# A change to a kernel

A Trainium2 kernel in raw Bass. Each change is traced through the code before it is run; then its result is given, and at the end why.

## The inputs

The reference program's inputs, by name, type and shape:

~~~text
L0_attn_x: float32 [8, 512, 128]
L0_attn_ln_g: float32 [128]
L0_attn_ln_b: float32 [128]
L0_attn_Wq: float32 [128, 128]
L0_attn_bq: float32 [128]
L0_attn_Wk: float32 [128, 128]
L0_attn_bk: float32 [128]
L0_attn_Wv: float32 [128, 128]
L0_attn_bv: float32 [128]
L0_attn_Wp: float32 [128, 128]
L0_attn_Wo: float32 [128, 128]
L0_attn_bo: float32 [128]
L0_attn_u_bias: float32 [16, 8]
L0_attn_v_bias: float32 [16, 8]
L0_ffn_rW: float32 [128, 8]
L0_ffn_rb: float32 [8]
L0_ffn_W1: float32 [8, 128, 512]
L0_ffn_b1: float32 [8, 512]
L0_ffn_W2: float32 [8, 512, 128]
L0_ffn_b2: float32 [8, 128]
L0_ffn_sW1: float32 [2, 128, 512]
L0_ffn_sb1: float32 [2, 512]
L0_ffn_sW2: float32 [2, 512, 128]
L0_ffn_sb2: float32 [2, 128]
L0_c: float32 [8, 128]
L0_wmod: float32 [128, 768]
L1_attn_Wq: float32 [128, 128]
L1_attn_Wk: float32 [128, 128]
L1_attn_Wv: float32 [128, 128]
L1_attn_Wo: float32 [128, 128]
L1_attn_lq1: float32 [8]
L1_attn_lk1: float32 [8]
L1_attn_lq2: float32 [8]
L1_attn_lk2: float32 [8]
L1_ffn_router_w: float32 [8, 128]
L1_ffn_router_b: float32 [8]
L1_ffn_w1: float32 [8, 128, 512]
L1_ffn_b1: float32 [8, 512]
L1_ffn_w2: float32 [8, 512, 128]
L1_ffn_b2: float32 [8, 128]
L1_ffn_gamma: float32 [128]
L1_ffn_beta: float32 [128]
L1_c: float32 [8, 128]
L1_wmod: float32 [128, 768]
~~~

## The kernel

This version passes the check below. Parts that the changes do not touch are left out, as marked.

~~~python
import math
from contextlib import ExitStack
import concourse.bass as bass
from concourse import mybir
F32 = mybir.dt.float32
BF16 = mybir.dt.bfloat16
ALU = mybir.AluOpType
ACT = mybir.ActivationFunctionType
AX_X = mybir.AxisListType.X
P = 128
B = 8
S = 512
D = 128
NB = S // P
HG = 4
GH = 4
DH = 8
NG = B * HG
# ... lines 19 to 23 left out
HID = 512
HC = HID // P
NE = 8
NSH = 2
# ... lines 28 to 36 left out
def build(nc, a, out):
    with ExitStack() as ctx:
        def sb(name, shape, dt=F32, scope=ctx):
            return scope.enter_context(nc.sbuf_tensor(name, shape, dt))
        def sem(name):
            return ctx.enter_context(nc.semaphore(name))
# ... lines 43 to 47 left out
        ws_d = dram("ws_d", [HG, KC, GH * 2 * P], BF16)
# ... lines 49 to 69 left out
        tie_low = sb("tie_low", [P, NE * NE])
# ... lines 71 to 78 left out
        rows = sb("rows", [1, P + NE])
        lam_in = sb("lam_in", [1, 4 * DH])
        up_hi, up_lo = sb("up_hi", [P, NE + NSH, HID], BF16), sb("up_lo", [P, NE + NSH, HID], BF16)
        down_hi, down_lo = sb("down_hi", [P, NE + NSH, HC, D], BF16), sb("down_lo", [P, NE + NSH, HC, D], BF16)
        up_b = sb("up_b", [P, NE + NSH + 1, HC])
        up1_w = sb("up1_w", [P, HID])
        down1_w = sb("down1_w", [P, HC, D])
        router_w = sb("router_w", [P, NE])
        down_b = sb("down_b", [NE, D])
        down_b2 = sb("down_b2", [NE, D])
        eps_col = sb("eps_col", [P, 1])
        ones_col = sb("ones_col", [P, 1])
# ... lines 91 to 94 left out
        lam_cols = sb("lam_cols", [P, 4])
        silu_a = sb("silu_a", [P, 2 * B])
        silu_b = sb("silu_b", [P, 2 * B])
        mod_sb = sb("mod_sb", [P, 2, B, 6])
        gate_t = sb("gate_t", [P, 2 * B * 2])
        gate_s = sb("gate_s", [P, 2 * B * 2])
        lam_t = sb("lam_t", [1, 8 + 2 * DH])
        bank = [ctx.enter_context(nc.psum_tensor(n, [P, S], F32))
                for n in ("exp0", "exp1", "expdiag0", "expdiag1", "max0", "max1", "maxdiag", "outsum")]
        exp_bank, expdiag_bank, max_bank = bank[0:2], bank[2:4], bank[4:6]
        maxdiag_bank, out_bank = bank[6], bank[7]
        phase_done = sem("phase_done")
        def barrier(eng, k):
            eng.drain().then_inc(phase_done, 1)
            eng.wait_ge(phase_done, 5 * (k + 1))
        block = ctx.enter_context(nc.Block())
        load_const = sem("load_const")
        load_ffn = sem("load_ffn")
# ... lines 113 to 124 stand in the diff
        wp_part = [sb(f"wp_part{i}", [P, 2 * P], BF16, setup_scope) for i in range(3)]
        wpt = sb("wpt", [P, 2 * P], F32, setup_scope)
        wmod = sb("wmod", [P, 2, 6 * P], F32, setup_scope)
# ... lines 128 to 136 stand in the diff
                       (ones_row[:, :], a["c_ones"]), (rot_cos[:, :], a["c_cos"]), (rot_sin[:, :], a["c_sin"]),
                       (pe_f[:, :], a["c_pe"]), (vec[:, :], a["vec"]), (w0[:, :], a["w0"]), (wpt[:, :], a["wpt"]),
                       (w1w[:, :], a["w1w"]), (rows[:, :], a["rows"]), (wmod[:, :, :], a["wmod"]),
                       (ct[:, :, :], a["ct"]), (lam_in[:, :], a["lam_in"])]
        ffn_loads = [(up_w[:, :, :], a["up_w"]), (down_w[:, :, :, :], a["down_w"]), (up_b[:, :, :], a["up_b"]),
                     (up1_w[:, :], a["up1_w"]), (down1_w[:, :, :], a["down1_w"]),
                     (router_w[:, :], a["router_w"]), (down_b[:, :], a["down_b"])]
        col = {n: vec[:, i:i + 1] for i, n in enumerate(VEC)}
        def sat(steps, name):
            return steps.index(name) + 1
        def setup_sp(sp):
            for dst, src in const_loads:
                sp.dma_start(dst, src).then_inc(load_const, 16)
            for dst, src in ffn_loads:
                sp.dma_start(dst, src).then_inc(load_ffn, 16)
            sp.wait_ge(setup_dve, sat(S_DVE, "gate"))
            for layer in range(2):
                sp.dma_start(mod_d[layer].rearrange("b p m -> p b m"), mod_sb[:, layer]).then_inc(setup_store, 16)
            sp.wait_ge(setup_dve, sat(S_DVE, "wp3"))
            for slot in range(PARTS):
                for hg in range(HG):
# ... lines 158 to 164 stand in the diff
            vec_e.memset(ones_col[:, :], 1.0).then_inc(setup_dve, 1)
            v.wait_ge(load_const, 16 * len(const_loads))
            vec_e.tensor_tensor(qu_bias[:, :], col["bq"], col["u"], ALU.add).then_inc(setup_dve, 1)
            vec_e.tensor_tensor(qv_bias[:, :], col["bq"], col["v"], ALU.add).then_inc(setup_dve, 1)
            vec_e.tensor_tensor(sh_bias[:, :], col["sb2a"], col["sb2b"], ALU.add).then_inc(setup_dve, 1)
            vec_e.tensor_copy(identb[:, :], ident[:, :]).then_inc(setup_dve, 1)
            vec_e.tensor_copy(masks[:, :], masks_f[:, :]).then_inc(setup_dve, 1)
            vec_e.tensor_copy(pe_hi[:, :], pe_f[:, :]).then_inc(setup_dve, 1)
            v.wait_ge(setup_dve, sat(S_DVE, "pe_hi"))
            vec_e.tensor_tensor(pe_lo[:, :], pe_f[:, :], pe_hi[:, :], ALU.subtract).then_inc(setup_dve, 1)
            v.wait_ge(setup_act, sat(S_ACT, "silu_exp"))
            vec_e.tensor_scalar(silu_b[:, :], silu_a[:, :], 1.0, None, ALU.add).then_inc(setup_dve, 1)
            v.wait_ge(setup_dve, sat(S_DVE, "silu_1p"))
            vec_e.reciprocal(silu_a[:, :], silu_b[:, :]).then_inc(setup_dve, 1)
            v.wait_ge(setup_dve, sat(S_DVE, "silu_r"))
            vec_e.tensor_tensor(silu_b[:, :], silu_a[:, :], ct[:, :, :].rearrange("p l b -> p (l b)"),
                                ALU.mult).then_inc(setup_dve, 1)
            v.wait_ge(setup_pe, sat(S_PE, "mods"))
            vec_e.tensor_copy(mod_sb[:, :, :, :],
                              bank[0][:, 0:2 * 6 * B].rearrange("p (l m b) -> p l b m", l=2, m=6)
                              ).then_inc(setup_dve, 1)
            v.wait_ge(setup_dve, sat(S_DVE, "mods"))
            for m in (CA, CB):
                vec_e.tensor_scalar(mod_sb[:, :, :, m], mod_sb[:, :, :, m], 1.0, None, ALU.add).then_inc(setup_dve, 1)
# ... lines 189 to 191 left out
            vec_e.tensor_scalar(g_t, gates, 0.0, 2.0, ALU.is_ge, ALU.mult).then_inc(setup_dve, 1)
            vec_e.scalar_tensor_tensor(out=g_s, in0=gates, scalar=-1.0, in1=gates, op0=ALU.mult,
                                       op1=ALU.max).then_inc(setup_dve, 1)
            v.wait_ge(setup_dve, sat(S_DVE, "abs"))
            vec_e.tensor_scalar(g_s, g_s, 0.25, None, ALU.max).then_inc(setup_dve, 1)
            v.wait_ge(setup_dve, sat(S_DVE, "mag"))
            vec_e.scalar_tensor_tensor(out=gates, in0=g_t, scalar=-1.0, in1=g_s, op0=ALU.add,
                                       op1=ALU.mult).then_inc(setup_dve, 1)
            for i in range(2):
                vec_e.tensor_tensor(lam_t[:, 8 + i * DH:8 + (i + 1) * DH], lam_in[:, 2 * i * DH:(2 * i + 1) * DH],
                                    lam_in[:, (2 * i + 1) * DH:(2 * i + 2) * DH], ALU.mult).then_inc(setup_dve, 1)
            for i in range(2):
                v.wait_ge(setup_dve, sat(S_DVE, f"lam_p{i + 1}"))
                vec_e.tensor_reduce(lam_t[:, i:i + 1], lam_t[:, 8 + i * DH:8 + (i + 1) * DH], AX_X,
                                    ALU.add).then_inc(setup_dve, 1)
            v.wait_ge(setup_act, sat(S_ACT, "lam_e2"))
            vec_e.tensor_tensor(lam_t[:, 4:5], lam_t[:, 3:4], lam_t[:, 2:3], ALU.subtract).then_inc(setup_dve, 1)
            v.wait_ge(setup_dve, sat(S_DVE, "lam_d"))
            vec_e.tensor_scalar(lam_t[:, 5:6], lam_t[:, 4:5], -LAMBDA_INIT, None, ALU.add).then_inc(setup_dve, 1)
            def lam(i, n=1):
                return lam_t[:, i:i + n]
            v.wait_ge(setup_dve, sat(S_DVE, "lam_o"))
            vec_e.scalar_tensor_tensor(out=lam(6), in0=lam(5), scalar=-1.0, in1=lam(5), op0=ALU.mult,
                                       op1=ALU.max).then_inc(setup_dve, 1)
            v.wait_ge(setup_dve, sat(S_DVE, "lam_abs"))
            vec_e.tensor_scalar(lam(6), lam(6), 1.0, None, ALU.max).then_inc(setup_dve, 1)
            v.wait_ge(setup_dve, sat(S_DVE, "lam_max"))
            vec_e.reciprocal(lam_out[:, 0:1], lam(6)).then_inc(setup_dve, 1)
            v.wait_ge(setup_dve, sat(S_DVE, "lam_s"))
            vec_e.tensor_tensor(lam(7), lam_out[:, 0:1], lam_out[:, 0:1], ALU.mult).then_inc(setup_dve, 1)
            vec_e.tensor_tensor(lam_out[:, 1:2], lam_out[:, 0:1], lam(5), ALU.mult).then_inc(setup_dve, 1)
            v.wait_ge(setup_dve, sat(S_DVE, "lam_sq"))
            vec_e.tensor_scalar(lam_out[:, 2:3], lam(7), SQUARE_SUM_LIMIT / 16, None, ALU.mult).then_inc(setup_dve, 1)
            vec_e.tensor_scalar(lam_out[:, 3:4], lam(7), EPS, 1e-19, ALU.mult, ALU.max).then_inc(setup_dve, 1)
            v.wait_ge(setup_pe, sat(S_PE, "lam"))
            vec_e.tensor_copy(lam_cols[:, :], bank[1][:, 0:4]).then_inc(setup_dve, 1)
            src = wpt
            for i in range(3):
                vec_e.tensor_copy(wp_part[i][:, :], src[:, :]).then_inc(setup_dve, 1)
                if i < 2:
                    v.wait_ge(setup_dve, sat(S_DVE, f"wp{i + 1}"))
# ... lines 233 to 248 stand in the diff
                                 scale=-1.0).then_inc(setup_act, 1)
# ... lines 250 to 259 stand in the diff
            for layer in range(2):
                for m in range(6):
                    c0 = (layer * 6 + m) * B
                    mm = nc.tensor.matmul(bank[0][:, c0:c0 + B], wmod[:, layer, m * P:(m + 1) * P],
                                          silu_b[:, layer * B:(layer + 1) * B], start=True, stop=True)
            mm.then_inc(setup_pe, 1)
            pe.wait_ge(setup_dve, sat(S_DVE, "lam_eps"))
            nc.tensor.matmul(bank[1][:, 0:4], ones_row[:, :], lam_out[:, :], start=True, stop=True).then_inc(setup_pe, 1)
        heads_scope = ExitStack()
        qs = [sb(f"qs{i}", [KM + 1, GH, S], BF16, heads_scope) for i in range(2)]
        ks = [sb(f"ks{i}", [KM + 1, GH, S], BF16, heads_scope) for i in range(2)]
        qvs = [sb(f"qvs{i}", [KC, GH, S], BF16, heads_scope) for i in range(2)]
        wps = [sb(f"wps{i}", [KC, GH, 2 * P], BF16, heads_scope) for i in range(2)]
        val = [sb(f"val{i}", [P, NB, GH, 32], F32, heads_scope) for i in range(2)]
        a_hi = [sb(f"a_hi{i}", [P, GH, AW], BF16, heads_scope) for i in range(2)]
# ... lines 275 to 285 left out
        heads_scope.close()
# ... lines 287 to 294 left out
        def one(ap, b):
            return ap[b] if isinstance(b, int) else ap[bass.ds(b, 1)].squeeze(0)
        def groups(ap, b):
            return ap[HG * b:HG * (b + 1)] if isinstance(b, int) else ap[bass.ds(HG * b, HG)]
# ... lines 299 to 304 left out
        class Count:
            def __init__(self, name):
                self.sem, self.credit = sem(name), CREDIT
                counts.append(self)
            def at(self, value):
                return value + self.credit
# ... lines 311 to 314 left out
            def at(self, step, b):
                return self.credit * (b + 1) + self.steps.index(step) + 1
        class Layernorm:
# ... lines 318 to 341 left out
            def center(self, v, tag, b, src, pe_steps, dve_steps):
                v.wait_ge(pe_steps.sem, pe_steps.at(f"{tag}_mean", b))
                nc.vector.tensor_tensor(self.centered[:, :], src[:, :], self.stat[:, :], ALU.subtract).then_inc(dve_steps.sem, 1)
            def norm(self, v, tag, b, act_steps, dve_steps):
                v.wait_ge(act_steps.sem, act_steps.at(f"{tag}_rstd", b))
                nc.vector.tensor_tensor(self.normed[:, :], self.centered[:, :], self.rstd[:, :], ALU.mult).then_inc(dve_steps.sem, 1)
            def affine(self, v, tag, b, dst, mul, add, dve_steps):
                v.wait_ge(dve_steps.sem, dve_steps.at(f"{tag}_norm", b))
                nc.vector.tensor_scalar(dst[:, :], self.normed[:, :], mul, add, ALU.mult, ALU.add).then_inc(dve_steps.sem, 1)
        ln0 = Layernorm("ln0_", bank[6])
        ln1 = Layernorm("ln1_", bank[7])
        def split_part(queue, eng, i, src, parts, remainder, steps, tag, b):
            if i:
                src = remainder
                queue.wait_ge(steps.sem, steps.at(f"{tag}_r{i}", b))
            eng.tensor_tensor(parts[i][:, :], src[:, :], ones_col[:, :].broadcast_to([P, S]), ALU.mult).then_inc(steps.sem, 1)
            if i < 2:
                queue.wait_ge(steps.sem, steps.at(f"{tag}_{i + 1}", b))
                eng.tensor_tensor(remainder[:, :], src[:, :], parts[i][:, :], ALU.subtract).then_inc(steps.sem, 1)
        def split(queue, eng, src, parts, remainder, steps, tag, b):
            for i in range(3):
                split_part(queue, eng, i, src, parts, remainder, steps, tag, b)
        SPLIT = ("1", "r1", "2", "r2", "3")
        def elements(t, stages):
# ... lines 366 to 381 stand in the diff
        p0_dve = Steps("p0_dve", "x_t", "a_center", "a_norm", "a_mod")
        p1_dve = Steps("p1_dve", "b_center", "b_norm", "b_mod")
        p0_act, p1_act = Steps("p0_act", "a_square", "a_log", "a_rstd"), Steps("p1_act", "b_square", "b_log", "b_rstd")
        p0_pe, p1_pe = Steps("p0_pe", "x_t", "a_mean", "a_var"), Steps("p1_pe", "b_mean", "b_var")
        p2_dve = Steps("p2_dve", "qu", "qv", "k", "edge_prod", *(f"qu_{i}" for i in SPLIT), *(f"k_{i}" for i in SPLIT))
        p2_act = Steps("p2_act", "v_t", "v_x", "edge")
        p2_pe = Steps("p2_pe", "q", "k", "v_t", "v_x", "edge")
        p2_pool = Steps("p2_pool", *(f"qv_{i}" for i in SPLIT))
        stack_dmas = 16 * PARTS
        x_v = a["x"].rearrange("b (t p) d -> b p t d", p=P)
        def proj_sp(sp):
            def load_x(b):
                sp.wait_ge(p0_pe.sem, p0_pe.at("x_t", b - 1))
                sp.dma_start(x_tok[:, :, :], one(x_v, b)).then_inc(x_loaded.sem, 16)
            def load_mod(b):
                sp.wait_ge(p0_dve.sem, p0_dve.at("a_mod", b - 1))
                sp.dma_start(modv[:, :], one(mod_d[0], b)).then_inc(mod_loaded.sem, 16)
            def store_x(b):
                sp.wait_ge(p0_dve.sem, p0_dve.at("x_t", b))
                sp.dma_start(one(xt_d, b), xt[:, :]).then_inc(xt_stored.sem, 16)
            def stage2(b):
                sp.wait_ge(p2_act.sem, p2_act.at("v_x", b))
                sp.dma_start(one(vt_d, b), vt[:, :]).then_inc(v_stored.sem, 16)
                sp.dma_start(groups(vx_d, b).rearrange("g p n -> p g n"), vx[:, :].rearrange("p g t h d -> p g (t h d)")
                             ).then_inc(v_stored.sem, 16)
                sp.wait_ge(p2_act.sem, p2_act.at("edge", b))
                sp.dma_start(one(ed_d, b), edge[:, :]).then_inc(edge_stored.sem, 16)
# ... lines 409 to 411 left out
                store_stack(sp, qv_d, b, part_qv, Q_PARTS, qv_stored.sem)
                sp.wait_ge(p2_dve.sem, p2_dve.at("k_3", b))
                store_stack(sp, ks_d, b, part_k, K_PARTS, k_stored.sem)
            def body(adaln_of, _, project_of):
                if adaln_of is not None:
                    load_mod(adaln_of)
                    store_x(adaln_of)
                    if not isinstance(adaln_of, int) or adaln_of + 1 < B:
# ... lines 420 to 424 left out
            for t in range(PROJ_STAGES - 1):
                body(*elements(t, PROJ_STAGES))
            with sp.Fori(PROJ_STAGES - 1, B - 1) as t:
                body(*elements(t, PROJ_STAGES))
            for t in range(B - 1, B + PROJ_STAGES - 1):
                body(*elements(t, PROJ_STAGES))
# ... lines 431 to 433 left out
        def proj_v(v):
# ... lines 435 to 445 left out
            def biases(b):
                v.wait_ge(p2_pe.sem, p2_pe.at("q", b))
                ve.tensor_scalar(qu[:, :], bank[0][:, :], qu_bias[:, :], None, ALU.add).then_inc(p2_dve.sem, 1)
                v.wait_ge(p2_pool.sem, p2_pool.at("qv_3", b - 1))
                ve.tensor_scalar(qv[:, :], bank[0][:, :], qv_bias[:, :], None, ALU.add).then_inc(p2_dve.sem, 1)
                v.wait_ge(p2_pe.sem, p2_pe.at("k", b))
                ve.tensor_scalar(kt[:, :], bank[1][:, :], col["bk"], None, ALU.add).then_inc(p2_dve.sem, 1)
                v.wait_ge(p2_dve.sem, p2_dve.at("k", b))
                v.wait_ge(p2_pe.sem, p2_pe.at("edge", b - 1))
                ve.tensor_tensor(edge_prod[:, 0:S - 1], qu[:, 0:S - 1], kt[:, 1:S], ALU.mult).then_inc(p2_dve.sem, 1)
# ... lines 456 to 480 left out
                if adaln_of is not None:
                    a_modulate(adaln_of)
                if project_of is not None:
                    for i in range(3):
                        k_part(i, project_of)
            ve.memset(vx[:, :, :, :, :], 0.0).then_inc(p_init, 1)
            v.wait_ge(p_init, 1)
            ve.memset(vx[:, :, :, :, DH:2 * DH], 1.0).then_inc(p_init, 1)
            ve.memset(edge_prod[:, S - 1:S], 0.0).then_inc(p_init, 1)
            ve.memset(edge[:, S - 1:S], BIG).then_inc(p_init, 1)
            for t in range(PROJ_STAGES - 1):
                body(*elements(t, PROJ_STAGES))
            with v.Fori(PROJ_STAGES - 1, B) as t:
                body(*elements(t, PROJ_STAGES))
# ... lines 495 to 501 stand in the diff
        def proj_a(act):
            def values(b):
                act.wait_ge(v_stored.sem, v_stored.at(32 * b))
                act.wait_ge(p2_pe.sem, p2_pe.at("v_t", b))
                nc.scalar.activation(vt[:, :], bank[2][:, :], ACT.Identity, bias=col["bv"]).then_inc(p2_act.sem, 1)
                act.wait_ge(p2_pe.sem, p2_pe.at("v_x", b))
                for t in range(NB):
                    last = nc.scalar.copy(vx[:, :, t, :, 0:DH],
                                          bank[3][:, t * P:(t + 1) * P].rearrange("p (g h d) -> p g h d", g=HG, h=GH))
                last.then_inc(p2_act.sem, 1)
            def edges(b):
                act.wait_ge(edge_stored.sem, edge_stored.at(16 * b))
                act.wait_ge(p2_pe.sem, p2_pe.at("edge", b))
                nc.scalar.copy(edge[:, 0:S - 1], bank[5][:, 0:S - 1]).then_inc(p2_act.sem, 1)
# ... lines 516 to 532 left out
            for t in range(PROJ_STAGES - 1):
                body(*elements(t, PROJ_STAGES))
            with act.Fori(PROJ_STAGES - 1, B) as t:
                body(*elements(t, PROJ_STAGES))
            for t in range(B, B + PROJ_STAGES - 1):
                body(*elements(t, PROJ_STAGES))
        def proj_t(pe):
            def turn(b):
                pe.wait_ge(x_loaded.sem, x_loaded.at(16 * (b + 1)))
                pe.wait_ge(p0_dve.sem, p0_dve.at("x_t", b - 1))
                for t in range(NB):
                    mm = nc.tensor.transpose(bank[4][:, t * P:(t + 1) * P], x_tok[:, t, :], ident[:, :])
# ... lines 545 to 565 left out
            def edges(b):
                pe.wait_ge(p2_dve.sem, p2_dve.at("edge_prod", b))
                pe.wait_ge(p2_act.sem, p2_act.at("edge", b - 1))
                nc.tensor.matmul(bank[5][:, :], head_ones[:, :], edge_prod[:, :], start=True, stop=True
# ... lines 570 to 587 left out
            for t in range(PROJ_STAGES - 1):
                body(*elements(t, PROJ_STAGES))
            with pe.Fori(PROJ_STAGES - 1, B) as t:
                body(*elements(t, PROJ_STAGES))
            for t in range(B, B + PROJ_STAGES - 1):
                body(*elements(t, PROJ_STAGES))
        def layer0_heads():
# ... lines 595 to 631 left out
            def load_pos(sp, g, r, par):
                sp.dma_start(qvs[par][:, :, :].rearrange("k h n -> k (h n)"), one(qv_d, g)).then_inc(pos_loaded[par].sem, 16)
                sp.dma_start(wps[par][:, :, :].rearrange("k h n -> k (h n)"),
                             one(ws_d, g % HG)).then_inc(pos_loaded[par].sem, 16)
            def load_qk(sp, g, par):
                sp.dma_start(qs[par][0:KC].rearrange("k h n -> k (h n)"), one(qs_d, g)).then_inc(qk_loaded[par].sem, 16)
                sp.dma_start(ks[par][0:KC].rearrange("k h n -> k (h n)"), one(ks_d, g)).then_inc(qk_loaded[par].sem, 16)
            def load_val(sp, g, par):
                sp.dma_start(val[par][:, :, :, :].rearrange("p t h d -> p (t h d)"), one(vx_d, g)).then_inc(val_loaded[par].sem, 16)
            def send_max(sp, g, par):
# ... lines 642 to 644 left out
                sp.dma_start(one(nm_d, g), neg_max[0:P:32, :]).then_inc(neg_max_sent.sem, 16)
            def sp_group(sp, g, par, nxt):
                if nxt is not None:
# ... lines 648 to 650 left out
                    if not (isinstance(gn, int) and gn + 1 >= NG):
# ... lines 652 to 658 left out
            def store(sp, g):
                if isinstance(g, int) and g < 0:
                    return
                sp.wait_ge(out_copied.sem, out_copied.at(g + 1))
                sp.dma_start(one(o_d, g).rearrange("r h n -> h r n"), out_sb[:, :]).then_inc(out_stored.sem, 16)
# ... lines 664 to 724 left out
            def pe_exp(pe, g, par, jb, h):
# ... lines 726 to 738 left out
                if jb:
                    position(dst[:, 0:j0], 0, slice(1, j0 + 1))
                    nc.tensor.matmul(dst[:, j0 - 1:j0], identb[:, :], corner_t, start=False, stop=False, skip_group_check=True)
                position(dst[:, j0:S], S, slice(j0, S))
# ... lines 743 to 748 left out
                position(dia, 0, slice(j0 + 1, j0 + P + 1))
# ... lines 750 to 772 left out
            def pe_group(pe, g, r, par, nxt):
                for s in range(16):
# ... lines 775 to 777 left out
                    if s == 1 and not (isinstance(g, int) and g == 0):
# ... lines 779 to 795 left out
            def dve_rotations(v, n):
                for h in range(GH):
                    for k, (dst, table) in enumerate(((rot_c, rot_cos), (rot_s, rot_sin))):
# ... lines 799 to 801 left out
                        nc.vector.tensor_tensor(dst[h % 2][:, :], max_bank[k][:, :], table[:, :],
                                                ALU.mult).then_inc(max_used.sem, 1)
            def dve_maxima(v, n):
# ... lines 805 to 819 left out
                nc.vector.tensor_scalar(neg_max[:, :], maxdiag_bank[:, :], -1.0, None, ALU.mult).then_inc(neg_max_ready.sem, 1)
            def dve_out(v, g):
                if isinstance(g, int) and g < 0:
# ... lines 823 to 845 left out
            def pool_prepare(g, n, par):
                for h in range(GH):
                    step = 3 * (GH * n + h)
                    g.wait_ge(max_used.sem, max_used.at(n_max * n + 2 * h + 2))
                    nc.gpsimd.tensor_tensor(a_full[h % 2][:, :], rot_c[h % 2][:, :], rot_s[h % 2][:, :],
                                            ALU.add).then_inc(a_steps.sem, 1)
                    if h == 0:
                        g.wait_ge(exp_ready.sem, exp_ready.at(16 * (n - 1) + 1))
                    nc.gpsimd.tensor_tensor(a_hi[par][:, h, 0:S], rot_c[h % 2][:, :], rot_s[h % 2][:, :],
                                            ALU.add).then_inc(a_steps.sem, 1)
                    g.wait_ge(a_steps.sem, a_steps.at(step + 2))
                    nc.gpsimd.tensor_tensor(a_lo[par][:, h, 0:S], a_full[h % 2][:, :], a_hi[par][:, h, 0:S],
                                            ALU.subtract).then_inc(a_steps.sem, 1)
# ... lines 859 to 881 left out
        ffn_scope = ExitStack()
# ... lines 883 to 893 left out
        logits = fsb("logits", [P, NB, NE])
        top = fsb("top", [P, NB])
        cmp_gt, cmp_eq = fsb("cmp_gt", [P, NB, NE, NE]), fsb("cmp_eq", [P, NB, NE, NE])
        rank, raw = fsb("rank", [P, NB, NE]), fsb("raw", [P, NB, NE])
        raw_sum = fsb("raw_sum", [P, NB])
        w_tok = fsb("w_tok", [P, NB, NE])
        w_t, w_kept = fsb("w_t", [NE, S]), fsb("w_kept", [NE, S])
        w_all = fsb("w_all", [P, NE, S])
        hid = [fsb(f"hid{i}", [P, HC, S]) for i in range(2)]
        hid_hi = [fsb(f"hid_hi{i}", [P, HC, S], BF16) for i in range(2)]
        hid_lo = [fsb(f"hid_lo{i}", [P, HC, S], BF16) for i in range(2)]
        term = [fsb(f"term{i}", [P, S]) for i in range(2)]
        moe = fsb("moe", [P, S])
        vx1 = fsb("vx1", [P, HG, NB, GH, 32])
        ffn_scope.close()
        w_d = dram("w_d", [B, NE, S])
        EXPERTS = [NE + i for i in range(NSH)] + list(range(NE))
# ... lines 911 to 935 left out
        merge_dmas = 16 * (5 + HG)
# ... lines 937 to 943 left out
        def ffn_sp(sp):
            def loads(b):
# ... lines 946 to 949 left out
                for hg in range(HG):
                    sp.dma_start(negm[32 * hg:32 * hg + 32, :], groups(nm_d, b)[hg].unsqueeze(0).broadcast_to([DH, GH, S])
                                 ).then_inc(merge_loaded.sem, 16)
                sp.dma_start(edge_in[:, :], one(ed_d, b)).then_inc(merge_loaded.sem, 16)
                sp.dma_start(v_next[:, 0:S - 1], one(vt_d, b)[:, 1:S]).then_inc(merge_loaded.sem, 16)
                sp.dma_start(xt[:, :], one(xt_d, b)).then_inc(merge_loaded.sem, 16)
                sp.wait_ge(f1_dve.sem, f1_dve.at("keep_mod", b - 1))
                sp.dma_start(modv[:, :], one(mod_d[0], b)).then_inc(mod0_loaded.sem, 16)
            def send_weights(b):
                sp.wait_ge(f1_dve.sem, f1_dve.at("w_t", b))
                sp.dma_start(one(w_d, b), w_t[:, :]).then_inc(w_sent.sem, 16)
            def spread_weights(b):
                sp.wait_ge(w_sent.sem, w_sent.at(16 * (b + 1)))
                sp.wait_ge(f2_dve.sem, f2_dve.at("x2", b - 1))
                sp.dma_start(w_all[:, :, :], one(w_d, b).partition_broadcast(P)).then_inc(w_spread.sem, 16)
            def load_mod1(b):
                sp.wait_ge(f3_dve.sem, f3_dve.at("d_mod", b - 1))
                sp.dma_start(modn[:, :], one(mod_d[1], b)).then_inc(mod1_loaded.sem, 16)
            def store_x2(b):
                sp.wait_ge(f2_dve.sem, f2_dve.at("x2", b))
                sp.dma_start(one(x1t_d, b), x2[:, :]).then_inc(x2_stored.sem, 16)
# ... lines 971 to 999 left out
        def ffn_v(v):
            ve = nc.vector
            def merge(b):
                v.wait_ge(merge_loaded.sem, merge_loaded.at(merge_dmas * (b + 1)))
                ve.scalar_tensor_tensor(out=new_max[:, :], in0=negm[:, :], scalar=-1.0, in1=edge_in[:, :],
                                        op0=ALU.mult, op1=ALU.max).then_inc(f1_dve.sem, 1)
                v.wait_ge(f1_dve.sem, f1_dve.at("new_max", b))
                ve.scalar_tensor_tensor(out=arg[:, 0, :], in0=negm[:, :], scalar=-1.0, in1=new_max[:, :],
                                        op0=ALU.mult, op1=ALU.subtract).then_inc(f1_dve.sem, 1)
                ve.tensor_tensor(arg[:, 1, :], edge_in[:, :], new_max[:, :], ALU.subtract).then_inc(f1_dve.sem, 1)
            def merged(b):
                v.wait_ge(f1_act.sem, f1_act.at("w_b", b))
                ve.tensor_tensor(num[:, :], num[:, :], wgt[:, 0, :], ALU.mult).then_inc(f1_dve.sem, 1)
                ve.tensor_tensor(head[:, :], v_next[:, :], wgt[:, 1, :], ALU.mult).then_inc(f1_dve.sem, 1)
                v.wait_ge(f1_dve.sem, f1_dve.at("v_b", b))
                ve.tensor_tensor(num[:, :], num[:, :], head[:, :], ALU.add).then_inc(f1_dve.sem, 1)
# ... lines 1016 to 1018 left out
                ve.tensor_tensor(head[:, :], num[:, :], new_max[:, :], ALU.mult).then_inc(f1_dve.sem, 1)
            def residual1(b):
                v.wait_ge(f1_pe.sem, f1_pe.at("attn", b))
                v.wait_ge(mod0_loaded.sem, mod0_loaded.at(16 * (b + 1)))
                ve.tensor_scalar(new_max[:, :], bank[6][:, :], col["bo"], modv[:, GA:GA + 1], ALU.add,
                                 ALU.mult).then_inc(f1_dve.sem, 1)
                v.wait_ge(f1_dve.sem, f1_dve.at("attn", b))
                ve.tensor_tensor(x1[:, :], xt[:, :], new_max[:, :], ALU.add).then_inc(f1_dve.sem, 1)
# ... lines 1027 to 1029 left out
            def router(b):
                v.wait_ge(f1_pe.sem, f1_pe.at("router", b))
                ve.tensor_copy(logits[:, :, :].rearrange("p t e -> p (t e)"), bank[6][:, 0:NB * NE]).then_inc(f1_dve.sem, 1)
# ... lines 1033 to 1035 left out
                ve.tensor_tensor(raw[:, :, :], logits[:, :, :], top[:, :].unsqueeze(2).broadcast_to([P, NB, NE]),
                                 ALU.subtract).then_inc(f1_dve.sem, 1)
                other = logits[:, :, :].unsqueeze(2).broadcast_to([P, NB, NE, NE])
                this = logits[:, :, :].unsqueeze(3).broadcast_to([P, NB, NE, NE])
# ... lines 1040 to 1044 left out
                ve.tensor_tensor(eq_v, eq_v, tie_low[:, :].unsqueeze(1).broadcast_to([P, NB, NE * NE]),
                                 ALU.mult).then_inc(f1_dve.sem, 1)
                v.wait_ge(f1_dve.sem, f1_dve.at("tie", b))
                ve.tensor_tensor(gt_v, gt_v, eq_v, ALU.add).then_inc(f1_dve.sem, 1)
                v.wait_ge(f1_dve.sem, f1_dve.at("cmp", b))
                ve.tensor_reduce(rank[:, :, :], cmp_gt[:, :, :, :], AX_X, ALU.add).then_inc(f1_dve.sem, 1)
# ... lines 1051 to 1054 left out
                ve.tensor_tensor(w_tok[:, :, :], raw[:, :, :], rank[:, :, :], ALU.mult).then_inc(f1_dve.sem, 1)
                v.wait_ge(f1_dve.sem, f1_dve.at("raw", b))
                ve.tensor_reduce(raw_sum[:, :], w_tok[:, :, :], AX_X, ALU.add).then_inc(f1_dve.sem, 1)
# ... lines 1058 to 1060 left out
                ve.tensor_tensor(w_tok[:, :, :], w_tok[:, :, :], top[:, :].unsqueeze(2).broadcast_to([P, NB, NE]),
                                 ALU.mult).then_inc(f1_dve.sem, 1)
            def weights(b):
                v.wait_ge(f1_pe.sem, f1_pe.at("w_t", b))
                v.wait_ge(w_sent.sem, w_sent.at(16 * b))
                ve.tensor_copy(w_t[:, :], bank[6][0:NE, :]).then_inc(f1_dve.sem, 1)
# ... lines 1067 to 1072 left out
            def split_h(b):
                v.wait_ge(up_ready.sem, up_ready.at(NX * HC * b))
                ve.tensor_copy(h_hi[:, :], ht[:, :]).then_inc(f1_dve.sem, 1)
                v.wait_ge(f1_dve.sem, f1_dve.at("h_hi", b))
                ve.tensor_tensor(h_lo[:, :], ht[:, :], h_hi[:, :], ALU.subtract).then_inc(f1_dve.sem, 1)
            def split_hidden(b, i):
                v.wait_ge(down_done.sem, down_done.at(NX * b + i - 1))
                for c in range(HC):
                    v.wait_ge(gelu_done.sem, gelu_done.at(NX * HC * b + HC * i + c + 1))
                    ve.tensor_copy(hid_hi[i % 2][:, c, :], hid[i % 2][:, c, :]).then_inc(hid_split_v.sem, 1)
                    if c % 2:
                        v.wait_ge(hid_split_v.sem, hid_split_v.at(6 * (NX * b + i) + (2 if c == 1 else 5)))
                        ve.tensor_tensor(hid_lo[i % 2][:, c, :], hid[i % 2][:, c, :], hid_hi[i % 2][:, c, :],
                                         ALU.subtract).then_inc(hid_split_v.sem, 1)
            def shared(b):
                v.wait_ge(down_done.sem, down_done.at(NX * b + NSH))
                v.wait_ge(summed.sem, summed.at(NE * b))
                v.wait_ge(f2_dve.sem, f2_dve.at("x2", b - 1))
                ve.tensor_scalar(moe[:, :], bank[4][:, :], sh_bias[:, :], 1.0 / NSH, ALU.add, ALU.mult).then_inc(f2_dve.sem, 1)
            def weigh(b, i):
                if i == NSH:
                    v.wait_ge(w_spread.sem, w_spread.at(16 * (b + 1)))
                v.wait_ge(down_done.sem, down_done.at(NX * b + i + 1))
                v.wait_ge(summed.sem, summed.at(NE * b + i - NSH - 1))
                ve.tensor_tensor(term[i % 2][:, :], bank[4 + i % 2][:, :], w_all[:, EXPERTS[i], :],
                                 ALU.mult).then_inc(weighted.sem, 1)
            def residual2(b):
                v.wait_ge(summed.sem, summed.at(NE * (b + 1)))
                v.wait_ge(x2_stored.sem, x2_stored.at(16 * b))
                ve.scalar_tensor_tensor(out=x2[:, :], in0=moe[:, :], scalar=mod_kept[:, GB:GB + 1], in1=x1_kept[:, :],
                                        op0=ALU.mult, op1=ALU.add).then_inc(f2_dve.sem, 1)
# ... lines 1104 to 1128 left out
            def both(b, ahead, behind):
# ... lines 1130 to 1136 left out
                for i in range(NSH, NX):
# ... lines 1138 to 1155 left out
                    if i > NSH:
# ... lines 1157 to 1175 left out
        def ffn_pool(g):
            def den_merge(b):
                g.wait_ge(f1_act.sem, f1_act.at("w_b", b))
                nc.gpsimd.tensor_tensor(den[:, :], den[:, :], wgt[:, 0, :], ALU.mult).then_inc(f1_pool.sem, 1)
                g.wait_ge(f1_pool.sem, f1_pool.at("d_a", b))
                nc.gpsimd.tensor_tensor(den[:, :], den[:, :], wgt[:, 1, :], ALU.add).then_inc(f1_pool.sem, 1)
            def split_hidden(b, i):
                for c in (0, 2):
                    g.wait_ge(hid_split_v.sem, hid_split_v.at(6 * (NX * b + i) + (1 if c == 0 else 4)))
                    nc.gpsimd.tensor_tensor(hid_lo[i % 2][:, c, :], hid[i % 2][:, c, :], hid_hi[i % 2][:, c, :],
                                            ALU.subtract).then_inc(hid_split_g.sem, 1)
            def add(b, i):
                if i == NSH:
                    g.wait_ge(f2_dve.sem, f2_dve.at("shared", b))
                g.wait_ge(weighted.sem, weighted.at(NE * b + i - NSH + 1))
                g.wait_ge(summed.sem, summed.at(NE * b + i - NSH))
                nc.gpsimd.tensor_tensor(moe[:, :], moe[:, :], term[i % 2][:, :], ALU.add).then_inc(summed.sem, 1)
# ... lines 1193 to 1196 left out
            def both(b, ahead, behind):
                for i in range(NX):
# ... lines 1199 to 1201 left out
                    if i > NSH:
                        add(b, i - 1)
                    if i == 5 and behind is not None:
                        split_k(behind)
                add(b, NX - 1)
            three_stages(g, den_merge, split_k, both)
        def ffn_a(act):
            def merge(b):
                for i, name in enumerate(("arg_a", "arg_b")):
# ... lines 1211 to 1215 left out
            def gelu(b, i):
                act.wait_ge(down_done.sem, down_done.at(NX * b + i - 1))
                for c in range(HC):
                    act.wait_ge(up_ready.sem, up_ready.at(NX * HC * b + HC * i + c + 1))
                    nc.scalar.activation(hid[i % 2][:, c, :], bank[c][:, :], ACT.Gelu,
                                         bias=up_b[:, EXPERTS[i], c:c + 1]).then_inc(gelu_done.sem, 1)
            def values(b):
                act.wait_ge(f3_pe.sem, f3_pe.at("v_x", b))
                act.wait_ge(v1_stored.sem, v1_stored.at(16 * b))
                for t in range(NB):
                    src = bank[7][:, t * P:(t + 1) * P].rearrange("p (g h d) -> p g h d", g=HG, h=2)
                    for x in range(2):
                        last_copy = nc.scalar.copy(vx1[:, :, t, x:GH:2, 0:2 * DH], src)
# ... lines 1229 to 1257 left out
        def ffn_t(pe):
            def up(b, i):
                for c in range(HC):
                    pe.wait_ge(gelu_done.sem, gelu_done.at(NX * HC * b + HC * i + c - 3))
                    w = slice(c * P, (c + 1) * P)
                    nc.tensor.matmul(bank[c][:, :], up_hi[:, EXPERTS[i], w], h_hi[:, :], start=True, stop=False)
                    nc.tensor.matmul(bank[c][:, :], up_lo[:, EXPERTS[i], w], h_hi[:, :], start=False, stop=False)
                    nc.tensor.matmul(bank[c][:, :], up_hi[:, EXPERTS[i], w], h_lo[:, :], start=False, stop=True
                                     ).then_inc(up_ready.sem, 1)
            def down(b, i):
                is_shared = i < NSH
                out_ap = bank[4 if is_shared else 4 + i % 2][:, :]
                if i >= NSH + 1:
                    pe.wait_ge(weighted.sem, weighted.at(NE * b + i - NSH - 1))
                if i == NSH:
                    pe.wait_ge(f2_dve.sem, f2_dve.at("shared", b))
                if i == 0:
                    pe.wait_ge(weighted.sem, weighted.at(NE * b))
                if i == 1:
                    pe.wait_ge(f1_dve.sem, f1_dve.at("keep_w", b))
                    nc.tensor.matmul(out_ap, down_b2[:, :], w_kept[:, :], start=False, stop=False)
                e = NX * b + i
                for c in range(HC):
# ... lines 1281 to 1283 left out
                    hi, lo = hid_hi[i % 2][:, c, :], hid_lo[i % 2][:, c, :]
                    w_hi, w_lo = down_hi[:, EXPERTS[i], c, :], down_lo[:, EXPERTS[i], c, :]
                    nc.tensor.matmul(out_ap, w_hi, hi, start=(c == 0 and i != 1), stop=False)
                    nc.tensor.matmul(out_ap, w_lo, hi, start=False, stop=False)
                    mm = nc.tensor.matmul(out_ap, w_hi, lo, start=False, stop=(c == HC - 1 and i != 0))
# ... lines 1289 to 1295 left out
            def router(b):
                pe.wait_ge(f1_dve.sem, f1_dve.at("c_mod", b))
                for t in range(NB):
                    nc.tensor.matmul(bank[6][:, t * NE:(t + 1) * NE], ht[:, t * P:(t + 1) * P], router_w[:, :],
                                     start=True, stop=False)
                    mm = nc.tensor.matmul(bank[6][:, t * NE:(t + 1) * NE], ones_row[:, :], rows[:, P:P + NE],
                                          start=False, stop=True)
                mm.then_inc(f1_pe.sem, 1)
            def turn_weights(b):
                pe.wait_ge(f1_dve.sem, f1_dve.at("w_tok", b))
                for t in range(NB):
                    mm = nc.tensor.transpose(bank[6][0:NE, t * P:(t + 1) * P], w_tok[:, t, :], ident[:, :])
# ... lines 1308 to 1368 left out
        h1_scope = ExitStack()
# ... lines 1370 to 1377 left out
        h1_scope.close()
# ... lines 1379 to 1393 left out
        def following(g, k, r):
            if isinstance(g, int) and g + 1 >= NG:
                return None
            return g + 1, (k + 1) % H1_BUFS, r + (k + 1) // H1_BUFS
        def h1_sp(sp):
            def load(g, k):
                for dst, src in ((q_h1, qs1_d), (k_h1, ks1_d)):
                    sp.dma_start(dst[k][0:KC].rearrange("k h n -> k (h n)"), one(src, g)).then_inc(h1_loaded[k].sem, 16)
                sp.dma_start(val_h1[k][:, :, :, :].rearrange("p t h d -> p (t h d)"), one(vx1_d, g)).then_inc(h1_loaded[k].sem, 16)
            def group(g, k, r):
                sp.wait_ge(h1_copied.sem, h1_copied.at(g + 1))
                sp.dma_start(one(o1_d, g), out_sb1[:, :]).then_inc(h1_stored.sem, 16)
                if not isinstance(g, int):
# ... lines 1407 to 1484 left out
        def h1_v(v):
# ... lines 1486 to 1492 left out
            def negatives(n, k):
# ... lines 1494 to 1497 left out
                ve.tensor_scalar(neg_max1[KM:KM + GH, :], bank[6][KM:KM + GH, :], -1.0, None,
                                 ALU.mult).then_inc(h1_negated.sem, 1)
                v.wait_ge(h1_negated.sem, h1_negated.at(n + 1))
                v.wait_ge(h1_exp_ready.sem, h1_exp_ready.at(UNITS * (n - 1) + 1))
                ve.tensor_copy(q_h1[k][KM:KM + GH, :, :], neg_max1[KM:KM + GH, :].unsqueeze(1).broadcast_to([GH, GH, S])
# ... lines 1503 to 1522 left out
            for k in range(H1_BUFS):
                for h in range(GH):
                    ve.tensor_copy(k_h1[k][KM:KM + GH, h, :],
                                   identb[KM:KM + GH, KM + h:KM + h + 1].broadcast_to([GH, S])).then_inc(h1_init, 1)
# ... lines 1527 to 1580 left out
        def tail_sp(sp):
# ... lines 1582 to 1588 left out
            def load_residual(b):
                sp.wait_ge(t2_dve.sem, t2_dve.at("x3", b - 1))
                sp.dma_start(xt[:, :], one(x1t_d, b)).then_inc(x1_loaded.sem, 16)
                sp.wait_ge(t2_dve.sem, t2_dve.at("e_mod", b - 1))
                sp.dma_start(modt[:, :], one(mod_d[1], b)).then_inc(modt_loaded.sem, 16)
            def load_gate(b):
                sp.wait_ge(t4_dve.sem, t4_dve.at("x4", b - 1))
                sp.dma_start(modt_out[:, :], one(mod_d[1], b)).then_inc(modt_out_loaded.sem, 16)
            def store(b):
                sp.wait_ge(t5_act.sem, t5_act.at("out", b))
                sp.dma_start(one(out_v, b), out_tok[:, :, :]).then_inc(out_done.sem, 16)
# ... lines 1600 to 1615 left out
        def tail_v(v):
# ... lines 1617 to 1620 left out
            def merge(b):
                v.wait_ge(num_loaded.sem, num_loaded.at(32 * (b + 1)))
                v.wait_ge(t0_dve.sem, t0_dve.at("r_0", b))
                ve.scalar_tensor_tensor(out=num2[0][:, :], in0=num2[0][:, :], scalar=lam_cols[:, 0:1],
                                        in1=rec2[0][:, :], op0=ALU.mult, op1=ALU.mult).then_inc(t0_dve.sem, 1)
                v.wait_ge(t0_dve.sem, t0_dve.at("r_1", b))
                ve.tensor_tensor(num2[1][:, :], num2[1][:, :], rec2[1][:, :], ALU.mult).then_inc(t0_dve.sem, 1)
                v.wait_ge(t0_dve.sem, t0_dve.at("n_1", b))
                v.wait_ge(t1_dve.sem, t1_dve.at("o_norm", b - 1))
                ve.scalar_tensor_tensor(out=diff[:, :], in0=num2[1][:, :], scalar=lam_cols[:, 1:2], in1=num2[0][:, :],
                                        op0=ALU.mult, op1=ALU.add).then_inc(t0_dve.sem, 1)
            def diff_norm(b):
                v.wait_ge(t1_act.sem, t1_act.at("o_rstd", b))
                ve.scalar_tensor_tensor(out=limited[:, :], in0=bank[4][:, :], scalar=lam_cols[:, 2:3],
                                        in1=ln2.rstd[:, :], op0=ALU.is_lt, op1=ALU.mult).then_inc(t1_dve.sem, 1)
                v.wait_ge(t1_dve.sem, t1_dve.at("o_limit", b))
                v.wait_ge(t2_pe.sem, t2_pe.at("attn", b - 1))
                ve.scalar_tensor_tensor(out=diff_normed[:, :], in0=diff[:, :], scalar=1.0 - LAMBDA_INIT,
                                        in1=limited[:, :], op0=ALU.mult, op1=ALU.mult).then_inc(t1_dve.sem, 1)
            def residual3(b):
# ... lines 1641 to 1644 left out
                ve.scalar_tensor_tensor(out=x3[:, :], in0=bank[6][:, :], scalar=modt[:, GA:GA + 1], in1=xt[:, :],
                                        op0=ALU.mult, op1=ALU.add).then_inc(t2_dve.sem, 1)
# ... lines 1647 to 1654 left out
            def expert(b):
                v.wait_ge(t3_pe.sem, t3_pe.at("down", b))
                ve.scalar_tensor_tensor(out=ffn_out[:, :], in0=bank[7][:, :], scalar=col["l1_b2"], in1=h3[:, :],
                                        op0=ALU.add, op1=ALU.add).then_inc(t3_dve.sem, 1)
# ... lines 1659 to 1661 left out
            def residual4(b):
# ... lines 1663 to 1666 left out
                ve.scalar_tensor_tensor(out=x4[:, :], in0=final[:, :], scalar=modt_out[:, GB:GB + 1],
                                        in1=x3_late[:, :], op0=ALU.mult, op1=ALU.add).then_inc(t4_dve.sem, 1)
# ... lines 1669 to 1703 left out
        def tail_a(act):
            def relu(b, c):
                act.wait_ge(t3_pe.sem, t3_pe.at(f"up{c}", b))
                nc.scalar.activation(act_hid[:, c, :], bank[c][:, :], ACT.Relu,
                                     bias=up_b[:, NX, c:c + 1]).then_inc(t3_act.sem, 1)
            def output(b):
                act.wait_ge(t5_pe.sem, t5_pe.at("out", b))
                act.wait_ge(out_done.sem, out_done.at(16 * b))
                nc.scalar.copy(out_tok[:, :, :].rearrange("p t d -> p (t d)"), bank[5][:, :]).then_inc(t5_act.sem, 1)
# ... lines 1713 to 1893 left out
def lay_out(t):
# ... lines 1895 to 1908 left out
    up_b = np.concatenate([t["L0_ffn_b1"], t["L0_ffn_sb1"], t["L1_ffn_b1"][0:1]])
# ... lines 1910 to 1937 left out
~~~

## The check

Each version is built for the chip and then run in the instruction-level simulator with its race detector on. The run must end, and the outputs must be finite and agree with the reference within bounds. A version can fail by a data race, a semaphore race, a deadlock, NaN or inf, wrong values, a read of memory that it has not written, or a refusal by the build. The simulator fills memory that was never written with NaN and refuses most reads of bytes that still belong to an earlier tile.

## Change 1, to the kernel above

~~~diff
--- before.py
+++ after.py
@@ -113,12 +113,11 @@
         setup_dve = sem("setup_dve")
         setup_act = sem("setup_act")
         setup_pe = sem("setup_pe")
-        setup_pool = sem("setup_pool")
         setup_store = sem("setup_store")
         S_DVE = ["eps", "ones", "bias_u", "bias_v", "bias_sh", "identb", "masks", "pe_hi", "pe_lo", "silu_1p", "silu_r", "silu",
                  "mods", "plus_ca", "plus_cb", "sign", "abs", "mag", "gate", "lam_p1", "lam_p2", "lam_s1", "lam_s2",
-                 "lam_d", "lam_o", "lam_abs", "lam_max", "lam_s", "lam_sq", "lam_ns", "lam_thr", "lam_eps", "lam_cols", "wp1", "wr1", "wp2", "wr2", "wp3", "down_b2", "up_lo"]
-        S_ACT = ["silu_exp", "lam_e1", "lam_e2", "down_hi", "up_hi"]
+                 "lam_d", "lam_o", "lam_abs", "lam_max", "lam_s", "lam_sq", "lam_ns", "lam_thr", "lam_eps", "lam_cols", "wp1", "wr1", "wp2", "wr2", "wp3"]
+        S_ACT = ["silu_exp", "lam_e1", "lam_e2"]
         S_PE = ["mods", "lam"]
         setup_scope = ExitStack()
         wp_rest = sb("wp_rest", [P, 2 * P], F32, setup_scope)
@@ -128,9 +127,18 @@
         ct = sb("ct", [P, 2, B], F32, setup_scope)
         pe_f = sb("pe_f", [P, 2 * S], F32, setup_scope)
         masks_f = sb("masks_f", [P, 4 * P + 2], F32, setup_scope)
-        up_w = sb("up_w", [P, NE + NSH, HID], F32, setup_scope)
-        down_w = sb("down_w", [P, NE + NSH, HC, D], F32, setup_scope)
         setup_scope.close()
+        PROJ_STAGES = 3
+        proj_scope = ExitStack()
+        x_tok = sb("x_tok", [P, NB, D], F32, proj_scope)
+        qv, vt = sb("qv", [P, S], F32, proj_scope), sb("vt", [P, S], F32, proj_scope)
+        rest_qv = sb("rest_qv", [P, S], F32, proj_scope)
+        part_qv = [sb(f"part_qv{i}", [P, S], BF16, proj_scope) for i in range(3)]
+        vx = sb("vx", [P, HG, NB, GH, 32], F32, proj_scope)
+        edge_prod, edge = sb("edge_prod", [P, S], F32, proj_scope), sb("edge", [P, S], F32, proj_scope)
+        up_w = sb("up_w", [P, NE + NSH, HID], F32, proj_scope)
+        down_w = sb("down_w", [P, NE + NSH, HC, D], F32, proj_scope)
+        proj_scope.close()
         const_loads = [(ident[:, :], a["c_ident"]), (masks_f[:, :], a["c_masks"]),
                        (mean_w[:, :], a["c_mean"]), (head_ones[:, :], a["c_headones"]),
                        (head16_mean[:, :], a["c_head16"]), (tie_low[:, :], a["c_tie"]),
@@ -158,7 +166,6 @@
                     sp.dma_start(ws_d[hg, slot * DH:(slot + 1) * DH].rearrange("d (h k) -> (d h) k", h=GH),
                                  wp_part[K_PARTS[slot]][32 * hg:32 * hg + 32, :]).then_inc(setup_store, 16)
             sp.wait_ge(setup_store, 16 * (2 + PARTS * HG))
-            sp.wait_ge(load_ffn, 16 * len(ffn_loads))
         def setup_v(v):
             vec_e = nc.vector
             vec_e.memset(eps_col[:, :], EPS).then_inc(setup_dve, 1)
@@ -233,16 +240,9 @@
                     vec_e.tensor_tensor(wp_rest[:, :], src[:, :], wp_part[i][:, :], ALU.subtract).then_inc(setup_dve, 1)
                     v.wait_ge(setup_dve, sat(S_DVE, f"wr{i + 1}"))
                 src = wp_rest
-            v.wait_ge(load_ffn, 16 * len(ffn_loads))
-            vec_e.tensor_scalar(down_b2[:, :], down_b[:, :], 2.0, None, ALU.mult).then_inc(setup_dve, 1)
-            v.wait_ge(setup_act, sat(S_ACT, "up_hi"))
-            vec_e.tensor_tensor(up_lo[:, :, :], up_w[:, :, :], up_hi[:, :, :], ALU.subtract).then_inc(setup_dve, 1)
         def setup_g(g):
             for count in counts:
                 g.sem_inc(count.sem, count.credit)
-            g.wait_ge(setup_act, sat(S_ACT, "down_hi"))
-            for e in range(NE + NSH):
-                nc.gpsimd.tensor_tensor(down_lo[:, e], down_w[:, e], down_hi[:, e], ALU.subtract).then_inc(setup_pool, 1)
         def setup_a(act):
             act.wait_ge(load_const, 16 * len(const_loads))
             nc.scalar.activation(silu_a[:, :], ct[:, :, :].rearrange("p l b -> p (l b)"), ACT.Exp,
@@ -250,10 +250,6 @@
             for i in range(2):
                 act.wait_ge(setup_dve, sat(S_DVE, f"lam_s{i + 1}"))
                 nc.scalar.activation(lam_t[:, 2 + i:3 + i], lam_t[:, i:i + 1], ACT.Exp).then_inc(setup_act, 1)
-            act.wait_ge(load_ffn, 16 * len(ffn_loads))
-            for part, whole in ((down_hi[:, :, :, :].rearrange("p e c d -> p (e c d)"), down_w[:, :, :, :].rearrange("p e c d -> p (e c d)")),
-                                (up_hi[:, :, :].rearrange("p e n -> p (e n)"), up_w[:, :, :].rearrange("p e n -> p (e n)"))):
-                nc.scalar.copy(part, whole).then_inc(setup_act, 1)
         def setup_t(pe):
             pe.wait_ge(load_const, 16 * len(const_loads))
             pe.wait_ge(setup_dve, sat(S_DVE, "silu"))
@@ -366,16 +362,9 @@
             if isinstance(t, int):
                 return [t - k if 0 <= t - k < B else None for k in range(stages)]
             return [t - k for k in range(stages)]
-        PROJ_STAGES = 3
-        proj_scope = ExitStack()
-        x_tok = sb("x_tok", [P, NB, D], F32, proj_scope)
-        qv, vt = sb("qv", [P, S], F32, proj_scope), sb("vt", [P, S], F32, proj_scope)
-        rest_qv = sb("rest_qv", [P, S], F32, proj_scope)
-        part_qv = [sb(f"part_qv{i}", [P, S], BF16, proj_scope) for i in range(3)]
-        vx = sb("vx", [P, HG, NB, GH, 32], F32, proj_scope)
-        edge_prod, edge = sb("edge_prod", [P, S], F32, proj_scope), sb("edge", [P, S], F32, proj_scope)
-        proj_scope.close()
         p_init = sem("p_init")
+        p_bias = sem("p_bias")
+        weight_parts = Count("weight_parts")
         x_loaded, mod_loaded = Count("x_loaded"), Count("mod_loaded")
         xt_stored, v_stored, edge_stored = Count("xt_stored"), Count("v_stored"), Count("edge_stored")
         qu_stored, qv_stored, k_stored = Count("qu_stored"), Count("qv_stored"), Count("k_stored")
@@ -495,7 +484,22 @@
             for t in range(B, B + PROJ_STAGES - 1):
                 body(*elements(t, PROJ_STAGES))
         def proj_pool(g):
+            def split_weights(e, count):
+                ones = ones_col[:, :].broadcast_to([P, HID])
+                for i, (hi, lo, whole) in enumerate(((up_hi, up_lo, up_w), (down_hi, down_lo, down_w))):
+                    if i == 0:
+                        hi_e, lo_e, whole_e = (one(x[:, :, :].rearrange("p e n -> e p n"), e) for x in (hi, lo, whole))
+                    else:
+                        hi_e, lo_e, whole_e = (one(x[:, :, :, :].rearrange("p e c d -> e p (c d)"), e) for x in (hi, lo, whole))
+                    nc.gpsimd.tensor_tensor(hi_e, whole_e, ones, ALU.mult).then_inc(weight_parts.sem, 1)
+                    g.wait_ge(weight_parts.sem, weight_parts.at(4 * count + 2 * i + 1))
+                    nc.gpsimd.tensor_tensor(lo_e, whole_e, hi_e, ALU.subtract).then_inc(weight_parts.sem, 1)
+            g.wait_ge(load_ffn, 16 * len(ffn_loads))
+            nc.gpsimd.tensor_tensor(down_b2[:, :], down_b[:, :], down_b[:, :], ALU.add).then_inc(p_bias, 1)
+            for i in range(NSH):
+                split_weights(NE + i, i)
             with g.Fori(0, B) as b:
+                split_weights(b, b + NSH)
                 g.wait_ge(p2_dve.sem, p2_dve.at("qv", b))
                 g.wait_ge(qv_stored.sem, qv_stored.at(stack_dmas * b))
                 split(g, nc.gpsimd, qv, part_qv, rest_qv, p2_pool, "qv", b)
~~~

### Trace

1. Hunks in order.
- Semaphore `setup_pool` goes. `S_DVE` loses "down_b2" and "up_lo", and `S_ACT` loses "down_hi" and "up_hi".
- `up_w` and `down_w` leave `setup_scope`. The whole `proj_scope` block moves up to just after `setup_scope.close()`, with both weights appended at its end.
- `setup_sp` loses its `load_ffn` wait.
- `setup_v` loses `down_b2` and `up_lo`, `setup_g` loses `down_lo`, and `setup_a` loses both copies.
- The old `proj_scope` block, after `ln1`, goes. `p_bias` and the Count `weight_parts` are added.
- `proj_pool` gains `split_weights`, the `load_ffn` wait and the `down_b2` add.

2. Step lists. The removed names were the last in each list: "down_b2" and "up_lo" after "wp3", "down_hi" and "up_hi" after "lam_e2". `sat` is an index plus one, so no remaining name shifts. The waits on "up_hi" and "down_hi" go with their blocks. These lists are sound.

3. Does the in-flight load of `up_w` hit setup buffers?
- `setup_scope`, in bytes per partition: `wp_rest` 1024, `wp_part` 3 x 512 = 1536, `wpt` 1024, `wmod` 6144, `ct` 64, `pe_f` 4096, `masks_f` 2056. The sum is 15944.
- `proj_scope` ahead of `up_w`: `x_tok`, `qv`, `vt`, `rest_qv` 4 x 2048 = 8192; `part_qv` 3 x 1024 = 3072; `vx` 4*4*4*32*4 = 8192; `edge_prod` and `edge` 4096. The sum is 23552.
- Both scopes open at the same stack level, so `up_w` begins 23552 above it, past 15944. Each weight is 10*512*4 = 20480 bytes, ending at 64512.

The setup-time load therefore clears the setup tensors.

4. The other half of `ffn_loads`: `up_b`, `router_w`, `up1_w`, `down1_w` are read by ScalarE and TensorE in later phases with no `load_ffn` wait of their own. Pool executes `g.wait_ge(load_ffn, 16 * len(ffn_loads))` in `proj_pool`. Its later `eng.drain().then_inc(phase_done, 1)` carries that order to every engine, if a barrier ends the phase as it does elsewhere; that call is left out. The full count, 16 x 7 = 112, is awaited, which is what the Trainium skill's DMA page asks for before data counts as landed.

5. `weight_parts` by hand.
- count 0: the up hi makes 1, the wait is 1, the up lo makes 2, the down hi makes 3, the wait is 3, the down lo makes 4.
- count 1: waits 5 and 7, ending at 8.
- Loop b = 0: count 2, waits 9 and 11. b = 4: count 6, waits 25 and 27. b = 7: count 9, waits 37 and 39, ending at 40.

Each wait equals the number of increments issued so far, so only all of them together can meet it. The credit comes from `for count in counts: g.sem_inc(count.sem, count.credit)` in setup, and the constructor appends the new Count to that list. Experts: 8 and 9 first, then 0 to 7, so all ten are written once. No semaphore race shows.

6. Operands. `"p e n -> e p n"` indexed at e leaves dim 0 as partitions and 512 contiguous elements; the down form merges `(c d)` to 512. `ones_col` broadcast to `[P, HID]` matches. fp32 in and bf16 out on GpSimd is already the form of `split_part`. All operands are SBUF, so the ban on GpSimd touching PSUM is not met. The register offset b reaches at most 7 of 10. `down_b2` as `down_b + down_b` equals the old times 2. No hardware rule that the Trainium skill states is broken by these operands.

7. Can the Pool work deadlock? The split precedes `g.wait_ge(p2_dve.sem, p2_dve.at("qv", b))` and depends only on `load_ffn`, posted by DMAs that wait on nothing. VectorE waits for "qv_3" of b - 1, which merely arrives later. There is no cycle.

8. What did the move of `proj_scope` change besides time? Scopes are stacked: tensors opened after a close take the closed scope's space, the premise by which setup, heads and ffn share bytes. In the old order `ln0 = Layernorm("ln0_", bank[6])` and `ln1 = Layernorm("ln1_", bank[7])` came before `proj_scope`. In the new order `proj_scope.close()` comes before both. Whatever SBUF the two objects take is now taken after the proj bytes were released. Does a Layernorm own SBUF? Its methods write `self.centered[:, :]` and `self.normed[:, :]` and read `self.rstd[:, :]`, each the size of a `[P, S]` tile. The constructor receives only a name prefix and one bank, which fits `stat`. The constructor's lines are left out, but the per-object prefix and these attributes leave tensors created at that call, with `sb`'s default scope `ctx`, as the reading.

9. Consequence of step 8. Three fp32 tiles of 2048 bytes per object make at least 12288 bytes for the two, starting at the level where `x_tok` starts, or higher by whatever lines 287 to 294 allocate. Proj occupies 0 to 64512 above that level. Only an unseen allocation above 52 KiB there would keep them wholly clear.

10. Are overlapping accesses ordered?
- If `ln0.centered` falls on `x_tok`: `load_x(b+1)` waits only for `p0_pe.at("x_t", b)`, while `center` waits for "a_mean" of b and then writes on VectorE. DMA and VectorE have nothing between them.
- If on `vx` or `edge`: ScalarE writes `vx` for an older element while VectorE writes `normed` in the same loop pass, with no wait between the two writes.
- If on `up_w` or `down_w`: the load has no awaiter but Pool, so VectorE writes land beside an in-flight DMA and beside Pool's reads.

Every placement inside the region gives unordered writes by different engines in the projection phase.

11. Did the same overlap exist harmlessly before? `heads_scope` also closes before `ln0`, but the heads run in another phase behind a barrier. Of the scopes closed before `ln0`, only proj shares a phase with `ln0` and `ln1`, through `a_center` and `b_center`. The new position is therefore unlike the heads' one.

12. Space. Proj at 64512 is less than the printed ffn tensors alone: `w_all` 16384, `hid` 16384, `hid_hi` and `hid_lo` 16384, `vx1` 8192, `term` 4096, `moe` 2048, `w_t` and `w_kept` 4096 make 67584. The peak does not move to proj from what is printed, so a refusal for space is unlikely.

13. Weighing. The counters, operands and load wait hold. The fault is allocation order: proj buffers released before the layernorm tiles are taken, with both used in one phase. The first thing met would be an unordered access pair on shared SBUF bytes, ahead of any wrong value. The residual doubt is the unseen constructor and lines 287 to 294. The forecast is a data race.

Verdict before the run: it fails with a data race (chance of passing: 24 in 100).

### Result

The version was refused by the build.

~~~text
AssertionError: Cannot rearrange SBTensorHandle or PSumTensorHandle across different partitions
  line 1851, in _: proj_pool(g)
  line 500, in proj_pool: split_weights(NE + i, i)
  line 491, in split_weights: hi_e, lo_e, whole_e = (one(x[:, :, :].rearrange("p e n -> e p n"), e) for x in (hi, lo, whole))
  line 491, in <genexpr>: hi_e, lo_e, whole_e = (one(x[:, :, :].rearrange("p e n -> e p n"), e) for x in (hi, lo, whole))
~~~

## Trying a fix

The message says that an SBUF handle cannot be rearranged across partitions. Line 491 asks for `"p e n -> e p n"`, which puts the expert dimension before the partitions; the change added it, and the down form `"p e c d -> e p (c d)"` repeats the slip. Step 6 accepted both. Partitions must stay in dim 0, so the experts are flattened into the free dimension and 512 elements are taken from `HID * e`, by slice or `bass.ds`.

The build stopped before any access ran, so steps 8 to 10 remain open: `ln0` and `ln1` likely take bytes released by the moved `proj_scope`. Opening it after them again, with the weights still inside, separates the bytes. `ffn_loads` must follow the weights; `setup_sp` reads that name only when called.

~~~diff
--- before.py
+++ after.py
@@ -129,15 +129,4 @@
         masks_f = sb("masks_f", [P, 4 * P + 2], F32, setup_scope)
         setup_scope.close()
-        PROJ_STAGES = 3
-        proj_scope = ExitStack()
-        x_tok = sb("x_tok", [P, NB, D], F32, proj_scope)
-        qv, vt = sb("qv", [P, S], F32, proj_scope), sb("vt", [P, S], F32, proj_scope)
-        rest_qv = sb("rest_qv", [P, S], F32, proj_scope)
-        part_qv = [sb(f"part_qv{i}", [P, S], BF16, proj_scope) for i in range(3)]
-        vx = sb("vx", [P, HG, NB, GH, 32], F32, proj_scope)
-        edge_prod, edge = sb("edge_prod", [P, S], F32, proj_scope), sb("edge", [P, S], F32, proj_scope)
-        up_w = sb("up_w", [P, NE + NSH, HID], F32, proj_scope)
-        down_w = sb("down_w", [P, NE + NSH, HC, D], F32, proj_scope)
-        proj_scope.close()
         const_loads = [(ident[:, :], a["c_ident"]), (masks_f[:, :], a["c_masks"]),
                        (mean_w[:, :], a["c_mean"]), (head_ones[:, :], a["c_headones"]),
@@ -147,7 +136,4 @@
                        (w1w[:, :], a["w1w"]), (rows[:, :], a["rows"]), (wmod[:, :, :], a["wmod"]),
                        (ct[:, :, :], a["ct"]), (lam_in[:, :], a["lam_in"])]
-        ffn_loads = [(up_w[:, :, :], a["up_w"]), (down_w[:, :, :, :], a["down_w"]), (up_b[:, :, :], a["up_b"]),
-                     (up1_w[:, :], a["up1_w"]), (down1_w[:, :, :], a["down1_w"]),
-                     (router_w[:, :], a["router_w"]), (down_b[:, :], a["down_b"])]
         col = {n: vec[:, i:i + 1] for i, n in enumerate(VEC)}
         def sat(steps, name):
@@ -363,4 +349,18 @@
                 return [t - k if 0 <= t - k < B else None for k in range(stages)]
             return [t - k for k in range(stages)]
+        PROJ_STAGES = 3
+        proj_scope = ExitStack()
+        x_tok = sb("x_tok", [P, NB, D], F32, proj_scope)
+        qv, vt = sb("qv", [P, S], F32, proj_scope), sb("vt", [P, S], F32, proj_scope)
+        rest_qv = sb("rest_qv", [P, S], F32, proj_scope)
+        part_qv = [sb(f"part_qv{i}", [P, S], BF16, proj_scope) for i in range(3)]
+        vx = sb("vx", [P, HG, NB, GH, 32], F32, proj_scope)
+        edge_prod, edge = sb("edge_prod", [P, S], F32, proj_scope), sb("edge", [P, S], F32, proj_scope)
+        up_w = sb("up_w", [P, NE + NSH, HID], F32, proj_scope)
+        down_w = sb("down_w", [P, NE + NSH, HC, D], F32, proj_scope)
+        proj_scope.close()
+        ffn_loads = [(up_w[:, :, :], a["up_w"]), (down_w[:, :, :, :], a["down_w"]), (up_b[:, :, :], a["up_b"]),
+                     (up1_w[:, :], a["up1_w"]), (down1_w[:, :, :], a["down1_w"]),
+                     (router_w[:, :], a["router_w"]), (down_b[:, :], a["down_b"])]
         p_init = sem("p_init")
         p_bias = sem("p_bias")
@@ -487,9 +487,10 @@
             def split_weights(e, count):
                 ones = ones_col[:, :].broadcast_to([P, HID])
+                cols = slice(HID * e, HID * (e + 1)) if isinstance(e, int) else bass.ds(HID * e, HID)
                 for i, (hi, lo, whole) in enumerate(((up_hi, up_lo, up_w), (down_hi, down_lo, down_w))):
                     if i == 0:
-                        hi_e, lo_e, whole_e = (one(x[:, :, :].rearrange("p e n -> e p n"), e) for x in (hi, lo, whole))
+                        hi_e, lo_e, whole_e = (x[:, :, :].rearrange("p e n -> p (e n)")[:, cols] for x in (hi, lo, whole))
                     else:
-                        hi_e, lo_e, whole_e = (one(x[:, :, :, :].rearrange("p e c d -> e p (c d)"), e) for x in (hi, lo, whole))
+                        hi_e, lo_e, whole_e = (x[:, :, :, :].rearrange("p e c d -> p (e c d)")[:, cols] for x in (hi, lo, whole))
                     nc.gpsimd.tensor_tensor(hi_e, whole_e, ones, ALU.mult).then_inc(weight_parts.sem, 1)
                     g.wait_ge(weight_parts.sem, weight_parts.at(4 * count + 2 * i + 1))
~~~

Partitions stay first and each view holds 512 contiguous elements, so the refusal should go. The scope again follows the layernorm tiles, which removes the suspected overlap. Its 64512 bytes stay below the 67584 printed for the ffn, which opens no lower, so space should hold. The risks are the register offset inside an SBUF row, a left-out tensor first used during the projection, and the semaphore total. A pass is the likelier outcome. Chance of passing: 77 in 100.

The patched version passed the check.

The run confirms that the version builds with the experts flattened and passes in the simulator; it was not run on a chip. The patch cures the refusal and keeps the Pool split. Neither moving `proj_scope` back nor flattening the experts was tested alone. That the move "separates the bytes", and that the ffn scope "opens no lower", are guesses at left-out lines. The 67584 bytes given as printed for the ffn leave out the smaller printed tensors, `logits` to `w_tok`; with these, taken as fp32, the sum is 70176, and 64512 is still below it. The move gives up the change's earlier placement of that scope. No other printed line needs mending.

## Why change 1 failed

The deciding rule is the builder's, known from the message: a rearrange of an `SBTensorHandle` or `PSumTensorHandle` must keep the partition axis in place, and it is judged before `one(...)` indexes the view. The Trainium skill's SBUF page states a kindred rule for the finished operand, whose partitions come from dim 0 alone.

Before the change, `down_w[:, e]` and `"p e n -> p (e n)"` kept p first.

On a chip. The build refuses this version, so no program exists and nothing reaches a chip.

The trace in hindsight. Step 6 went wrong: "`"p e n -> e p n"` indexed at e leaves dim 0 as partitions". It judged the view after indexing and never asked whether the rearrange itself may be built on an SBUF tensor. The printed code hints at this: `one` otherwise serves DRAM arrays with a leading index, and the other printed SBUF and PSUM rearranges keep p or k first. `"b p m -> p b m"` is applied to `mod_d`, in DRAM.

The race of steps 8 to 11 was never run. It assumed that the Layernorm objects take SBUF at construction. The patched version does not have that order, so its pass neither shows nor refutes the race.

Step 9 also erred in its number. To clear proj wholly, the Layernorm tiles must start 64512 bytes (63 KiB) up, not 52 KiB. The list of step 12 is not all of the printed ffn tensors, as its wording says, but its comparison holds. Step 13 repeats the error of step 6 when it says that the operands hold, and so it ranked a possible race above a refusal that comes first.

To carry over. When a change selects one slice of an SBUF or PSUM tensor by a rearrange followed by an index, check that the rearrange itself keeps the partition axis in dim 0, before the index is considered. A helper that indexes dim 0, written for DRAM arrays, would select a partition if it were given an on-chip tensor as it stands.
